# A change to a kernel

A Trainium2 kernel in raw Bass for eight cores. Each change is traced through the code before it is run; then its result is given, and at the end why.

## The inputs

From the reference program:

~~~python
kernel_name = 'mk_conv_attn_hybrid_d2_conv_nchw512_59d656'
~~~

The reference program's inputs, by name, type and shape, before any split over the cores:

~~~text
x: float32 [8, 512, 32, 32]
L0_conv_gn_w: float32 [512]
L0_conv_gn_b: float32 [512]
L0_conv_w_qkv: float32 [1536, 512]
L0_conv_b_qkv: float32 [1536]
L0_conv_w_proj: float32 [512, 512]
L0_conv_b_proj: float32 [512]
L1_attn_W_qkv: float32 [1536, 512]
L1_attn_b_qkv: float32 [1536]
L1_attn_W_out: float32 [512, 512]
L1_attn_b_out: float32 [512]
L1_ffn_qidx: int32 [512, 512]
L1_ffn_scales: float32 [4096]
L1_ffn_W: float32 [512, 512]
~~~

## The kernel

This version passes the check below. Parts that the changes do not touch are left out, as marked.

~~~python
from contextlib import ExitStack
import concourse.bass as bass
import numpy as np
from concourse import mybir
F32 = mybir.dt.float32
F32R = mybir.dt.float32r
I32 = mybir.dt.int32
ALU = mybir.AluOpType
ACT = mybir.ActivationFunctionType
AX_X = mybir.AxisListType.X
CORES = 8
P = 128
C, L = 512, 1024
CH = C // P
HEADS = 8
HD = C // HEADS
PAIRS = HEADS // 2
HALF = 512
SC = L // P
UNITS = PAIRS * SC
GROUPS = 32
GN_EPS = 1e-5
LN_EPS = 1e-5
NF4_BLOCK = 64
HI, LO = 0, 1
ALL_PASSES = (0, 1, 2)
SPLITS = ((HI, HI), (LO, HI), (HI, LO))
Q_SCALE = HD ** -0.5
NF4 = (-1.0, -0.6961928009986877, -0.5250730514526367, -0.39491748809814453, -0.28444138169288635,
       -0.18477343022823334, -0.09105003625154495, 0.0, 0.07958029955625534, 0.16093020141124725,
       0.24611230194568634, 0.33791524171829224, 0.44070982933044434, 0.5626170039176941,
       0.7229568362236023, 1.0)
QK_ORDER = [("K", 0, 0), ("Q", 0, 0), ("Q", 0, 1), ("K", 0, 1)]
QK_ORDER += [(kind, pair, half) for pair in range(1, PAIRS) for half in range(2) for kind in ("Q", "K")]
FIRST, SECOND, WHOLE = (0, 1), (2, 3), (0, 1, 2, 3)
PROLOGUE = QK_ORDER[:4] + [("V", 0)]
FILL = {
# ... lines 38 to 50 left out
W_MEAN_AT = (25, 26)
for _half, _k in enumerate(W_MEAN_AT):
    FILL[_k] = [(("W", _half), WHOLE)]
FILL_USERS = [(t, n % 4) for n, t in enumerate(PROLOGUE)]
_full = len(PROLOGUE)
for _k in sorted(FILL):
# ... lines 57 to 59 left out
        elif 0 in _chunks:
            FILL_USERS.append((_t, _full % 2))
            _full += 1
FILL_BANK = dict(FILL_USERS)
def fill_bank_user_before(tile):
    n = [t for t, _ in FILL_USERS].index(tile)
    earlier = [t for t, bank in FILL_USERS[:n] if bank == FILL_BANK[tile]]
    return earlier[-1] if earlier else None
def finished(k, place):
    return [t for t, chunks in FILL.get(k, [])[place:place + 1] if CH - 1 in chunks]
NF4_COUNTS = dict(enumerate((4, 2, 2, 3, 3, 2, 2, 2, 3, 3, 3, 3, 3, 2, 2, 2, 3, 2, 3, 3, 3, 2, 1, 1, 2, 2, 1), start=5))
NF4_STEPS, _done = {}, 0
for _k, _count in NF4_COUNTS.items():
    NF4_STEPS[_k] = range(_done, _done + _count)
    _done += _count
assert _done == len(NF4) * CH
NF4_ADDS = (len(NF4) - 1) * CH
W_SUM = {11: [(0, 1)], 13: [(0, 2)], 15: [(0, 3)], 17: [(1, 1)], 19: [(1, 2)], 21: [(1, 3)]}
W_CENTRE = {26: [(0, 0), (0, 1)], 27: [(0, 2), (0, 3)], 28: [(1, 0), (1, 1)], 29: [(1, 2), (1, 3)]}
W_HI = {29: (0,), 30: (1,), 31: (2, 3)}
EARLY_H = {29: 0, 30: 1}
WP_LO = {4 + c: c for c in range(CH)}
MAIN = ([("H", j) for j in range(8)] + [("K", n) for n in range(SC)] + [("V", n) for n in range(SC)]
        + [("WF", 0), ("WF", 1)] + [("M", p) for p in range(PAIRS)] + [("WF", 2), ("WF", 3)]
        + [("A", c) for c in range(CH)] + [("O", j) for j in range(8)] + [("Y", j) for j in range(8)])
MAIN_BANK = {t: n % 4 for n, t in enumerate(MAIN)}
LAST_PARTS = (slice(0, HALF // 2), slice(HALF // 2, HALF))
WARM_UP = 5
def program(nc, x, w_qk, w_v, w_proj, b_v0, vectors0, group_mean,
            w_kv, w_q, w_out, w_ffn, qidx, scales, b_k1, b_v1, vectors1, consts, out):
    with ExitStack() as ctx:
        def sem(name):
            return ctx.enter_context(nc.semaphore(name))
        KB = 1024
        base = -(-nc.sbuf_base // 32) * 32
        room = nc.sbuf_usable_end - base
        def place(name, at, shape, dt=F32):
            size = int(np.prod(shape[1:])) * 4
            assert at * KB + size <= room, (name, at * KB + size, room)
            return nc.alloc_sbuf_tensor_at(name, shape, dt, offset=base + int(at * KB))
# ... lines 100 to 112 left out
        nf4_q = place("nf4_q", 64, [P, CH, C], I32)
        nf4_w = place("nf4_w", 72, [P, CH, C])
# ... lines 115 to 130 left out
        raw_p = place("raw_p", 160, [P, CH, C])
        raw_qk = place("raw_qk", 176, [P, PAIRS, CH, 2 * P])
        a_sb = place("a_sb", 160, [P, 2, CH, L], F32R)
        a_whole = place("a_whole", 176, [P, CH, L])
        wffn = place("wffn", 160, [P, 2, CH, C], F32R)
        wlora = place("wlora", 176, [P, 2, CH, C], F32R)
        t2_split = place("t2_split", 160, [P, 2, CH, L], F32R)
        vs = place("vs", 192, [P, 2, 2 * HD])
        ones = place("ones", 192, [P, P], F32R)
        nf4_pick = place("nf4_pick", 193, [P, 4, C])
        bk_rows = place("bk_rows", 193, [P, C])
        bv1_rows = place("bv1_rows", 195, [P, C])
        ctx_sb = place("ctx_sb", 197, [P, PAIRS, P])
        k_max_run = place("k_max_run", 199, [P, C])
        bv0_rows = place("bv0_rows", 201, [P, C])
        total = place("total", 201, [P, HALF])
        w_total = [total, place("w_total1", 188, [P, HALF])]
        totals = [total, place("total1", 197, [P, HALF])]
        ob_parts = place("ob_parts", 193, [P, C])
        gmat = place("gmat", 203, [P, P])
        cst = place("cst", 203.5, [P, 3, P])
        MEAN_OF, ONES, IDENT = range(3)
        small_at = [205.0]
        def small(name, shape):
            at = small_at[0]
            small_at[0] += -(-int(np.prod(shape[1:])) * 4 // 32) * 32 / KB
            return place(name, at, shape)
        bias0 = small("bias0", [P, 5, CH])
        BQ, BK, BP, GW, GB = range(5)
        bias1 = small("bias1", [P, 2, CH])
        BQ1, BO1 = range(2)
        bq_scaled = small("bq_scaled", [P, CH])
        neg_half = small("neg_half", [P, CH])
        nf4_scale = small("nf4_scale", [P, CH, C // NF4_BLOCK])
        neg_max, row_sum, inv_sum = (small(n, [P, 2, 2]) for n in ("neg_max", "row_sum", "inv_sum"))
        st = small("st", [P, CH, 2, 6])
        mv = small("mv", [P, CH, 2])
        (g_mean, dev, dev2, spread, g_var, g_rstd, g_scale, g_tmp, g_shift, wl_sum, wl_mean, wq_sum, wq_mean, k_max,
         k_inv, m_bias, ob) = (small(n, [P, CH]) for n in (
             "g_mean", "dev", "dev2", "spread", "g_var", "g_rstd", "g_scale", "g_tmp", "g_shift", "wl_sum", "wl_mean",
             "wq_sum", "wq_mean", "k_max", "k_inv", "m_bias", "ob"))
        var_eps = small("var_eps", [P, 4, 4])
        rstd = small("rstd", [P, 4, 4])
        vec_split = place("vec_split", small_at[0], [P, 2, 4], F32R)
        s_ps = [ctx.enter_context(nc.psum_tensor(f"scores{h}", [P, L], F32)) for h in range(2)]
        pv_ps = ctx.enter_context(nc.psum_tensor("pv_ps", [P, L], F32))
        fill_ps = [ctx.enter_context(nc.psum_tensor(f"fill{i}", [P, HALF], F32)) for i in range(2)]
# ... lines 178 to 190 left out
        nf4_q_loaded, nf4_scale_loaded, wkv_loaded, rows1_loaded = (sem(n) for n in (
            "nf4_q_loaded", "nf4_scale_loaded", "wkv_loaded", "rows1_loaded"))
# ... lines 193 to 199 left out
            "wqk_hi", "wqk_split", "wv_hi", "wv_split", "wp_hi", "wp_split"))
        ready = {k: sem(f"{k}_tile_ready") for k in ("QK", "V", "W")}
        evacuated = {k: sem(f"{k}_tile_evacuated") for k in ("QK", "V", "W")}
        qk_tile_hi = sem("qk_tile_hi")
        scores_ready, max_ready, exp_done = ([sem(f"{n}{h}") for h in range(2)] for n in (
            "scores_ready", "max_ready", "exp_done"))
        inv_ready, vs_ready, pv_done, a_raw, a_hi, a_done = (sem(n) for n in (
            "inv_ready", "vs_ready", "pv_done", "a_raw", "a_hi", "a_done"))
        a_last = sem("a_last")
        nf4_picked, nf4_added, nf4_scaled = sem("nf4_picked"), sem("nf4_added"), sem("nf4_scaled")
        w_summed, wkv_hi, wkv_split = (sem(n) for n in ("w_summed", "wkv_hi", "wkv_split"))
        made = {k: sem(f"l1_{k}_made") for k in ("H", "K", "V", "WF", "M", "A", "O", "Y")}
        left = {k: sem(f"l1_{k}_left_psum") for k in ("H", "K", "V", "WF", "M", "A", "O", "Y")}
        t_hi, t_lo, t2_ready, t2_hi, t2_lo = (sem(n) for n in ("t_hi", "t_lo", "t2_ready", "t2_hi", "t2_lo"))
        ob_parted, total_ready, mean_ready, centred, squared, sq_total_ready = (sem(n) for n in (
            "ob_parted", "total_ready", "mean_ready", "centred", "squared", "sq_total_ready"))
        var_ready, eps_added, rstd_ready, diag_ready, rows_ready, rows_copied = (sem(n) for n in (
            "var_ready", "eps_added", "rstd_ready", "diag_ready", "rows_ready", "rows_copied"))
        max_taken, max_turned, k_max_ready, k_diag_ready, k_max_rows, k_shifted, k_exp = (sem(n) for n in (
# ... lines 219 to 230 left out
        def cols(half):
            return slice(half * HALF, (half + 1) * HALF)
        def tile_count(t):
            if t[0] in "QK":
                return "QK", QK_ORDER.index(t) + 1
            return t[0], t[1] + 1
        def left_fill_bank(t):
            kind, n = tile_count(t)
            return evacuated[kind], n * (CH if kind == "W" else 1)
        block = ctx.enter_context(nc.Block())
        @block.sync
        def _(sp):
            def copy_k(pair, half):
                sp.wait_ge(evacuated["QK"], tile_count(("K", pair, half))[1])
                c = cols(half)
                sp.dma_start(kk[64:128, 0, :, c].bitcast(F32), kk[0:64, 0, :, c].bitcast(F32)).then_inc(k_copied[half], 16)
                sp.dma_start(kk[0:64, 1, :, c].bitcast(F32), kk[64:128, 1, :, c].bitcast(F32)).then_inc(k_copied[half], 16)
# ... lines 248 to 265 left out
            sp.wait_ge(ready["V"], SC)
            sp.dma_start(nf4_q[:, :, :], qidx).then_inc(nf4_q_loaded, 16)
            sp.dma_start(nf4_scale[:, :, :], scales).then_inc(nf4_scale_loaded, 16)
            copy_k(1, 0)
            copy_k(1, 1)
            sp.wait_ge(ready["QK"], 8)
            sp.dma_start(wkv_raw[:, :, :], w_kv).then_inc(wkv_loaded, 16)
            for pair in range(2, PAIRS):
                for half in range(2):
                    copy_k(pair, half)
            sp.wait_ge(ready["QK"], 16)
            for i in range(CH):
                sp.dma_start(x_res[:, i, :], x[:, i, :]).then_inc(res_loaded[i], 16)
            sp.wait_ge(nf4_added, NF4_ADDS)
            sp.dma_start(bk_rows[:, :], b_k1.partition_broadcast(P)).then_inc(rows1_loaded, 16)
            sp.dma_start(bv1_rows[:, :], b_v1.partition_broadcast(P)).then_inc(rows1_loaded, 16)
            sp.wait_ge(wkv_split, CH)
            sp.dma_start(wffn_raw[:, :, :], w_ffn).then_inc(wffn_loaded, 16)
            sp.dma_start(wq[:, :, :], w_q).then_inc(wq_loaded, 16)
            sp.wait_ge(wl_hi, 1)
            sp.wait_ge(wl_split, 1)
            sp.dma_start(wo_raw[:, :, :], w_out).then_inc(wo_loaded, 16)
            for j in range(8):
                o, half = j % CH, j // CH
                for n, part in enumerate(LAST_PARTS if j == 7 else [slice(0, HALF)]):
                    sp.wait_ge(left["Y"], j + n + 1)
                    sp.dma_start(out[:, o, cols(half)][:, part], tok[:, o, cols(half)][:, part]).then_inc(stored, 16)
            sp.wait_ge(stored, 16 * 9)
        @block.tensor
        def _(pe):
            def split_product(out_ps, stationary, moving, steps=None, before_chunk=None):
                all_steps = [(c, a, m) for c in range(CH) for a, m in SPLITS]
                chunk = None
                for k in steps or range(len(all_steps)):
                    c, a, m = all_steps[k]
                    if before_chunk and c != chunk:
                        before_chunk(c)
                    chunk = c
                    mm = pe.matmul(out_ps, stationary(a, c), moving(m, c), start=(k == 0), stop=(k == len(all_steps) - 1))
                return mm
            def steps_of(chunks, passes=ALL_PASSES):
                return [len(SPLITS) * c + n for c in chunks for n in passes]
            def fill_tile(t, chunks, passes=ALL_PASSES):
                bank = tile_ps[FILL_BANK[t]]
                if 0 in chunks and 0 in passes and (before := fill_bank_user_before(t)):
                    pe.wait_ge(*left_fill_bank(before))
                steps = steps_of(chunks, passes)
                def input_ready(c, half):
                    if t in PROLOGUE:
                        pe.wait_ge(xn_hi, CH * half + c + 1)
                        if 2 in passes:
                            pe.wait_ge(xn_lo[c % 2], 2 * half + c // 2 + 1)
# ... lines 318 to 347 left out
            def values(k):
                pair, s = k // SC, k % SC
                pe.wait_ge(vs_ready, k + 1)
                for half in range(2):
                    if k == 0:
                        pe.wait_ge(evacuated["QK"], 4)
                    elif s == 0:
                        pe.wait_ge(a_raw, 2 * (pair - 1) + half + 1)
                    for h in range(2):
                        mm = pe.matmul(pv_ps[64 * h:64 * h + 64, cols(half)], vs[:, k % 2, h * HD:(h + 1) * HD],
                                       probs[:, k % 2, h, cols(half)], start=(s == 0), stop=(s == SC - 1))
                mm.then_inc(pv_done, 1)
            def main_bank(t):
                n = MAIN.index(t)
                if n >= 4:
                    kind, j = MAIN[n - 4]
                    pe.wait_ge(left[kind], j + 1)
                return main_ps[MAIN_BANK[t]]
# ... lines 366 to 405 left out
            def mean(job):
                pe.wait_ge(total_ready, job + 1)
                if job == 0:
                    pe.wait_ge(exp_done[1], UNITS)
                elif job == 2:
                    pe.wait_ge(rows_copied, 2)
                else:
                    pe.wait_ge(centred, CH * job)
                pe.matmul(rows_ps, cst[:, MEAN_OF, :], totals[job % 2][:, :], start=True, stop=True).then_inc(mean_ready, 1)
            def variance(job):
                pe.wait_ge(sq_total_ready, job + 1)
                for n in range(4):
                    mm = pe.matmul(var_ps[:, job, n:n + 1], totals[job % 2][:, n * P:(n + 1) * P], cst[:, MEAN_OF, 0:1], start=True, stop=True)
                mm.then_inc(var_ready, 1)
            def rows_of_diagonal(out_ps):
                for part in (HI, LO):
                    mm = pe.matmul(out_ps, ones[:, :], diag[:, part, :, :].rearrange("p a n -> p (a n)"), start=(part == HI),
                                   stop=(part == LO))
                return mm
            def rstd_to_rows(job):
                pe.wait_ge(diag_ready, job + 1)
                if job == 0:
                    pe.wait_ge(centred, CH * 2)
                elif job == 1:
                    pe.wait_ge(rows_copied, job)
                if job == 0:
                    pe.wait_ge(ones_made, 1)
                rows_of_diagonal(rstd_ps[job]).then_inc(rows_ready, 1)
            def tokens_product(kind, n, chunks):
                bank = main_bank((kind, n)) if 0 in chunks else main_ps[MAIN_BANK[kind, n]]
                pe.wait_ge(t_lo, CH * (n // 4 + 1))
                if kind == "K" and n == 0:
                    pe.wait_ge(wkv_split, CH)
                at = 0 if kind == "K" else C
                mm = split_product(bank, lambda a, c: t_split[:, a, c, n * P:(n + 1) * P], lambda m, c: wkv[:, m, c, at:at + C],
                                   steps_of(chunks))
                if CH - 1 in chunks:
                    mm.then_inc(made[kind], 1)
            def context(n):
                pe.wait_ge(left["V"], n + 1)
                pe.wait_ge(k_exp, n + 1)
                for p in range(PAIRS):
                    for h in range(2):
                        d = (2 * p + h) * HD
                        mm = pe.matmul(ctx_ps[64 * h:64 * h + 64, p, :], ke[:, n, d:d + HD], v1[:, n % 4, 2 * p + h, :],
                                       start=(n == 0 and p == 0), stop=(n == SC - 1), skip_group_check=True)
                mm.then_inc(ctx_made, 1)
            def ffn_matrix(d):
                bank = main_bank(("WF", d))
                if d == 0:
                    pe.wait_ge(wl_split, 1)
                    pe.wait_ge(wffn_split, 1)
                split_product(bank, lambda a, m: wlora[:, a, m, d * P:(d + 1) * P], lambda b, m: wffn[:, b, m, :])\
                    .then_inc(made["WF"], 1)
            def context_matrix(p):
                bank = main_bank(("M", p))
                pe.wait_ge(ctx_done, 1)
                pe.wait_ge(wq_centred, CH)
                pe.matmul(bank, ctx_sb[:, p, :], wq[:, p, :], start=True, stop=True).then_inc(made["M"], 1)
            def query_bias():
                for p in range(PAIRS):
                    mm = pe.matmul(vec_ps[:, 0, p:p + 1], ctx_sb[:, p, :], bias1[:, BQ1, p:p + 1], start=True, stop=True)
                mm.then_inc(mb_made, 1)
            def output_bias():
                pe.wait_ge(ob_parted, PAIRS)
                for o in range(CH):
                    mm = pe.matmul(vec_ps[:, 1, o:o + 1], ob_parts[:, o * P:(o + 1) * P], cst[:, ONES, 0:1], start=True, stop=True)
                mm.then_inc(ob_made, 1)
            def attention_matrix(c):
                bank = main_bank(("A", c))
                if c == 0:
                    pe.wait_ge(wo_split, 1)
                split_product(bank, lambda a, p: m1[:, a, p, c * P:(c + 1) * P], lambda m, p: wo[:, m, p, :],
                              before_chunk=(lambda p: pe.wait_ge(left["M"], p + 1)) if c == 0 else None).then_inc(made["A"], 1)
            def attention_out(j, chunks):
                o, half = j % CH, j // CH
                bank = main_bank(("O", j)) if 0 in chunks else main_ps[MAIN_BANK["O", j]]
                mm = split_product(bank, lambda a, c: a_mat[:, a, c, o * P:(o + 1) * P], lambda m, c: t_split[:, m, c, cols(half)],
                                   steps_of(chunks), (lambda c: pe.wait_ge(left["A"], c + 1)) if j == 0 else None)
                if CH - 1 in chunks:
                    mm.then_inc(made["O"], 1)
# ... lines 487 to 570 left out
        def _(act):
            def split_qk_weights(pair):
                act.wait_ge(qk_loaded[pair], 16)
                for n, scale in ((0, Q_SCALE), (P, 1.0)):
                    nc.scalar.activation(wqk[pair][:, HI, :, n:n + P], raw_qk[:, pair, :, n:n + P], ACT.Copy, scale=scale)\
                        .then_inc(qk_hi, 1)
# ... lines 577 to 594 left out
            def attention_hi(pair):
                act.wait_ge(pv_done, SC * (pair + 1))
                if pair == 0:
                    act.wait_ge(wp_split, CH)
                    act.wait_ge(qk_split, 2 * PAIRS)
                if pair < PAIRS - 1:
                    for half in range(2):
                        nc.scalar.activation(a_whole[:, pair, cols(half)], pv_ps[:, cols(half)], ACT.Copy).then_inc(a_raw, 1)
                else:
                    for half in range(2):
                        nc.scalar.activation(a_sb[:, HI, pair, cols(half)], pv_ps[:, cols(half)], ACT.Copy).then_inc(a_hi, 1)
            def attention_hi_of_raw(pair):
                for half in range(2):
                    act.wait_ge(a_raw, 2 * pair + half + 1)
                    nc.scalar.activation(a_sb[:, HI, pair, cols(half)], a_whole[:, pair, cols(half)], ACT.Copy).then_inc(a_hi, 1)
# ... lines 610 to 645 left out
            def token_hi(j):
                o, half = j % CH, j // CH
                act.wait_ge(left["H"], j + 1)
                nc.scalar.activation(t_split[:, HI, o, cols(half)], tok[:, o, cols(half)], ACT.Copy).then_inc(t_hi, 1)
            def square(job):
                for c in range(CH):
                    act.wait_ge(centred, CH * job + c + 1)
                    nc.scalar.activation(centred_t[:, c, :], centred_t[:, c, :], ACT.Square).then_inc(squared, 1)
            def copy_rows(job):
                act.wait_ge(rows_ready, job + 1)
                nc.scalar.activation(rstd_rows[job // 2][:, cols(job % 2)], rstd_ps[job], ACT.Copy).then_inc(rows_copied, 1)
            def matrix_hi(kind, n, dst, signal):
                act.wait_ge(made[kind], n + 1)
                nc.scalar.activation(dst[:, HI, n, :], main_ps[MAIN_BANK[kind, n]], ACT.Copy).then_inc(signal, 1)
            def row_sums(weights, sums, summed):
                for c in range(CH):
                    nc.scalar.activation(weights[:, c, :], weights[:, c, :], ACT.Copy, accum_out=sums[:, c:c + 1]).then_inc(summed, 1)
# ... lines 663 to 674 left out
            copy_rows(0)
            act.wait_ge(nf4_scaled, 1)
            row_sums(nf4_w, wl_sum, wl_summed)
            copy_rows(1)
            act.wait_ge(wl_centred, CH)
            nc.scalar.activation(wlora[:, HI, :, :], nf4_w[:, :, :], ACT.Copy).then_inc(wl_hi, 1)
            act.wait_ge(wq_loaded, 16)
            row_sums(wq, wq_sum, wq_summed)
# ... lines 683 to 696 left out
            def token2_hi(j):
                o, half = j % CH, j // CH
                act.wait_ge(t2_ready, j + 1)
                nc.scalar.activation(t2_split[:, HI, o, cols(half)], tok[:, o, cols(half)], ACT.Copy).then_inc(t2_hi, 1)
# ... lines 701 to 709 left out
        def _(dve):
            def split_qk_weights(pair):
                for n in range(2):
                    dve.wait_ge(qk_hi, 2 * pair + n + 1)
                    at = slice(n * P, (n + 1) * P)
                    hi, lo, raw = wqk[pair][:, HI, :, at].bitcast(F32), wqk[pair][:, LO, :, at], raw_qk[:, pair, :, at]
                    nc.vector.scalar_tensor_tensor(out=lo, in0=raw, scalar=(Q_SCALE, 1.0)[n], in1=hi, op0=ALU.mult,
                                                   op1=ALU.subtract).then_inc(qk_split, 1)
            def qk_tile(t):
# ... lines 719 to 721 left out
                for h in range(2):
# ... lines 723 to 728 left out
                    ins = nc.vector.scalar_tensor_tensor(out=dst, in0=ps[rows, :], scalar=add, in1=hi.bitcast(F32),
                                                         op0=ALU.add, op1=ALU.subtract)
                ins.then_inc(evacuated["QK"], 1)
            def v_tile(t):
                s = t[1]
                dve.wait_ge(ready["V"], s + 1)
                if s == 0:
                    dve.wait_ge(bv0_loaded, 16)
                    dve.wait_ge(wv_split, CH)
                nc.vector.tensor_tensor(v_sb[:, s, :], tile_ps[FILL_BANK[t]], bv0_rows[:, :], ALU.add)\
                    .then_inc(evacuated["V"], 1)
            def evacuate(tiles):
                for t in tiles:
                    if t[0] == "V":
                        v_tile(t)
                    elif t[0] in "QK":
                        qk_tile(t)
            def maximum(k, h):
                dve.wait_ge(scores_ready[h], k + 1)
                nc.vector.tensor_reduce(neg_max[:, k % 2, h:h + 1], s_ps[h][:, :], AX_X, ALU.max, negate=True)\
                    .then_inc(max_ready[h], 1)
            def nf4_step(step):
                level, quarter = step // CH, step % CH
                if step == 0:
                    dve.wait_ge(nf4_q_loaded, 16)
                add = step - CH
                if add >= 4:
                    dve.wait_ge(nf4_added, add - 3)
                dst = nf4_w[:, quarter, :] if level == 0 else nf4_pick[:, add % 4, :]
                nc.vector.tensor_scalar(dst, nf4_q[:, quarter, :], float(level), NF4[level], ALU.is_equal, ALU.mult)\
                    .then_inc(nf4_picked, 1)
            def w_sum(half, c):
                if c == 1:
                    dve.wait_ge(wkv_loaded, 16)
                    if half == 0:
                        dve.wait_ge(evacuated["V"], SC)
                    else:
                        dve.wait_ge(qk_split, 2 * PAIRS)
                else:
                    dve.wait_ge(w_summed, 3 * half + c - 1)
                nc.vector.tensor_tensor(w_total[half][:, :], wkv_raw[:, 0, cols(half)] if c == 1 else w_total[half][:, :],
                                        wkv_raw[:, c, cols(half)], ALU.add).then_inc(w_summed, 1)
            def w_centre(half, c):
                dve.wait_ge(ready["W"], half + 1)
                part = wkv_raw[:, c, cols(half)]
                nc.vector.tensor_tensor(part, part, tile_ps[FILL_BANK["W", half]], ALU.subtract)\
                    .then_inc(evacuated["W"], 1)
            nc.vector.memset(neg_half[:, :], -0.5).then_inc(const_made, 1)
            for i in range(CH):
                for half in range(2):
                    dve.wait_ge(x_loaded[i][half], 16)
                    nc.vector.bn_stats(st[:, i, half, :], x_in[:, i, cols(half)]).then_inc(stats_done, 1)
                dve.wait_ge(stats_done, 2 * (i + 1))
                ins = nc.vector.bn_aggr(mv[:, i, :], st[:, i, :, :])
            ins.then_inc(gn_chain, 1)
            dve.wait_ge(gn_tile, 1)
            nc.vector.tensor_tensor(dev[:, :], mv[:, :, 0], s_ps[0][:, 0:CH], ALU.subtract).then_inc(gn_chain, 1)
            nc.vector.tensor_copy(g_mean[:, :], s_ps[0][:, 0:CH]).then_inc(gn_chain, 1)
            dve.wait_ge(gn_chain, 2)
            nc.vector.tensor_tensor(dev2[:, :], dev[:, :], dev[:, :], ALU.mult).then_inc(gn_chain, 1)
            dve.wait_ge(gn_chain, 4)
            nc.vector.tensor_tensor(spread[:, :], dev2[:, :], mv[:, :, 1], ALU.add).then_inc(gn_chain, 1)
            dve.wait_ge(const_loaded, 32)
            nc.vector.tensor_scalar(bq_scaled[:, :], bias0[:, BQ, :], Q_SCALE, None, ALU.mult).then_inc(const_made, 1)
            nc.vector.tensor_tensor(g_tmp[:, :], g_mean[:, :], bias0[:, GW, :], ALU.mult).then_inc(gn_chain, 1)
            dve.wait_ge(gn_tile, 2)
            nc.vector.tensor_scalar(g_var[:, :], s_ps[1][:, 0:CH], GN_EPS, None, ALU.add).then_inc(gn_chain, 1)
            split_qk_weights(0)
            dve.wait_ge(gn_power, 1)
            nc.vector.tensor_tensor(g_tmp[:, :], g_tmp[:, :], g_rstd[:, :], ALU.mult).then_inc(gn_chain, 1)
            nc.vector.tensor_tensor(g_scale[:, :], g_rstd[:, :], bias0[:, GW, :], ALU.mult).then_inc(gn_chain, 1)
            dve.wait_ge(gn_chain, 9)
            nc.vector.tensor_tensor(g_shift[:, :], bias0[:, GB, :], g_tmp[:, :], ALU.subtract).then_inc(gn_chain, 1)
            dve.wait_ge(gn_chain, 10)
            for half in range(2):
                for c in range(CH):
                    nc.vector.tensor_scalar(xn_scaled[:, c, cols(half)], x_in[:, c, cols(half)], g_scale[:, c:c + 1],
                                            g_shift[:, c:c + 1], ALU.mult, ALU.add).then_inc(x_scaled, 1)
                    if c % 2 == 1:
                        dve.wait_ge(x_scaled, CH * half + c)
                        dve.wait_ge(xn_hi, CH * half + c)
                        nc.vector.tensor_tensor(xn[:, LO, c - 1, cols(half)], xn_scaled[:, c - 1, cols(half)], xn[:, HI, c - 1, cols(half)].bitcast(F32), ALU.subtract)\
                            .then_inc(xn_lo[0], 1)
            evacuate(PROLOGUE)
            for k in range(UNITS):
                maximum(k, 0)
                maximum(k, 1)
                evacuate(finished(k, 0))
                for step in NF4_STEPS.get(k, ()):
                    nf4_step(step)
                for half, c in W_SUM.get(k, ()):
                    w_sum(half, c)
                for half, c in W_CENTRE.get(k, ()):
                    w_centre(half, c)
                for h in range(2):
                    dve.wait_ge(exp_done[h], k + 1)
                if k >= 2:
                    dve.wait_ge(vs_ready, k - 1)
                nc.vector.reciprocal(inv_sum[:, k % 2, :], row_sum[:, k % 2, :]).then_inc(inv_ready, 1)
# ... lines 828 to 835 left out
            def token(j):
                o, half = j % CH, j // CH
                dve.wait_ge(made["H"], j + 1)
                dve.wait_ge(res_loaded[o], 16)
                nc.vector.scalar_tensor_tensor(out=tok[:, o, cols(half)], in0=main_ps[MAIN_BANK["H", j]],
                                               scalar=bias0[:, BP, o:o + 1], in1=x_res[:, o, cols(half)],
                                               op0=ALU.add, op1=ALU.add).then_inc(left["H"], 1)
            def token_lo(j):
                o, half = j % CH, j // CH
                dve.wait_ge(t_hi, j + 1)
                nc.vector.tensor_tensor(t_split[:, LO, o, cols(half)], tok[:, o, cols(half)],
                                        t_split[:, HI, o, cols(half)].bitcast(F32), ALU.subtract).then_inc(t_lo, 1)
            def centre(job):
                dve.wait_ge(mean_ready, job + 1)
                if job > 0:
                    dve.wait_ge(sq_total_ready, job)
                for c in range(CH):
                    nc.vector.tensor_tensor(centred_t[:, c, :], tok[:, c, cols(job % 2)], rows_ps, ALU.subtract)\
                        .then_inc(centred, 1)
            def add_eps(job):
                dve.wait_ge(var_ready, job + 1)
                nc.vector.tensor_scalar(var_eps[:, job, :], var_ps[:, job, :], LN_EPS, None, ALU.add).then_inc(eps_added, 1)
            def identity_times(vec, n):
                nc.vector.tensor_copy(vec_split[:, HI, :], vec).then_inc(vec_hi, 1)
                dve.wait_ge(vec_hi, n + 1)
                nc.vector.tensor_tensor(vec_split[:, LO, :], vec, vec_split[:, HI, :].bitcast(F32), ALU.subtract).then_inc(vec_lo, 1)
                dve.wait_ge(vec_lo, n + 1)
                return nc.vector.tensor_tensor(diag[:, :, :, :].rearrange("p s a n -> p (s a) n"),
                                               cst[:, IDENT, :].unsqueeze(1).to_broadcast([P, 8, P]),
                                               vec_split[:, :, :].bitcast(F32).rearrange("p s a -> p (s a)").unsqueeze(2)
                                               .to_broadcast([P, 8, P]), ALU.mult)
            def rstd_diagonal(job):
                dve.wait_ge(rstd_ready, job + 1)
                if job == 2:
                    dve.wait_ge(k_max_rows, 1)
                elif job > 0:
                    dve.wait_ge(rows_ready, job)
                identity_times(rstd[:, job, :], job if job < 2 else job + 1).then_inc(diag_ready, 1)
            def keys(n):
# ... lines 875 to 878 left out
                nc.vector.scalar_tensor_tensor(out=ke[:, n, :], in0=main_ps[MAIN_BANK["K", n]], scalar=rstd[:, n // 4, n % 4:n % 4 + 1],
                                               in1=bk_rows[:, :], op0=ALU.mult, op1=ALU.add).then_inc(left["K"], 1)
                if n > 0:
                    dve.wait_ge(left["K"], n + 1)
# ... lines 883 to 886 left out
            def vals(n):
                dve.wait_ge(made["V"], n + 1)
                if n == 0:
                    dve.wait_ge(ones_set, 1)
                elif n >= 4:
                    dve.wait_ge(ctx_made, n - 3)
                nc.vector.scalar_tensor_tensor(out=v1[:, n % 4, :, 0:HD],
                                               in0=main_ps[MAIN_BANK["V", n]].rearrange("p (h d) -> p h d", d=HD),
                                               scalar=rstd[:, n // 4, n % 4:n % 4 + 1],
                                               in1=bv1_rows[:, :].rearrange("p (h d) -> p h d", d=HD),
                                               op0=ALU.mult, op1=ALU.add).then_inc(left["V"], 1)
            def shift_keys(n):
                dve.wait_ge(k_max_rows, 1)
                nc.vector.tensor_tensor(ke[:, n, :], ke[:, n, :], kmax_ps, ALU.subtract).then_inc(k_shifted, 1)
            def matrix_lo(kind, n, dst, signal):
                dve.wait_ge(signal, n + 1)
                nc.vector.tensor_tensor(dst[:, LO, n, :], main_ps[MAIN_BANK[kind, n]], dst[:, HI, n, :].bitcast(F32),
                                        ALU.subtract).then_inc(left[kind], 1)
# ... lines 905 to 996 left out
            for o in range(CH):
                nc.vector.tensor_scalar(tok[:, o, :], tok[:, o, :], ob[:, o:o + 1], None, ALU.add).then_inc(biased, 1)
            for c in range(1, CH):
                matrix_lo("A", c, a_mat, a_mat_hi)
            def token2(j):
                o, half = j % CH, j // CH
                dve.wait_ge(made["O"], j + 1)
                dve.wait_ge(rows_copied, half + 1)
                if j >= 4:
                    dve.wait_ge(t2_ready, j - 3)
                nc.vector.tensor_tensor(scaled[:, j % 4, :], main_ps[MAIN_BANK["O", j]], rstd_rows[0][:, cols(half)], ALU.mult)\
                    .then_inc(left["O"], 1)
                dve.wait_ge(left["O"], j + 1)
                dve.wait_ge(biased, CH)
                part = tok[:, o, cols(half)]
                nc.vector.tensor_tensor(part, scaled[:, j % 4, :], part, ALU.add).then_inc(t2_ready, 1)
            def token2_lo(j):
                o, half = j % CH, j // CH
                dve.wait_ge(t2_hi, j + 1)
                nc.vector.tensor_tensor(t2_split[:, LO, o, cols(half)], tok[:, o, cols(half)],
                                        t2_split[:, HI, o, cols(half)].bitcast(F32), ALU.subtract).then_inc(t2_lo, 1)
            def result(j):
# ... lines 1019 to 1025 left out
                for n, (ps, part) in enumerate(parts):
                    dve.wait_ge(made["Y"], j + n + 1)
                    nc.vector.tensor_tensor(scaled[:, j % 4, part], ps, rstd_rows[1][:, cols(half)][:, part],
                                            ALU.mult).then_inc(scaled_ready, 1)
                    dve.wait_ge(scaled_ready, j + n + 1)
                    tokens = tok[:, o, cols(half)][:, part]
                    nc.vector.tensor_tensor(tokens, scaled[:, j % 4, part], tokens, ALU.add).then_inc(left["Y"], 1)
            token2(0)
            token2(1)
# ... lines 1035 to 1060 left out
        def _(pool):
            def power(dst, src):
                return nc.gpsimd.tensor_tensor(dst, src, neg_half[:, :], ALU.pow)
            pool.wait_ge(const_made, 1)
            pool.wait_ge(gn_chain, 7)
            power(g_rstd[:, :], g_var[:, :]).then_inc(gn_power, 1)
            for half in range(2):
                for c in range(1, CH, 2):
                    pool.wait_ge(x_scaled, CH * half + c + 1)
                    pool.wait_ge(xn_hi, CH * half + c + 1)
                    nc.gpsimd.tensor_tensor(xn[:, LO, c, cols(half)], xn_scaled[:, c, cols(half)], xn[:, HI, c, cols(half)].bitcast(F32), ALU.subtract)\
                        .then_inc(xn_lo[1], 1)
            for c in range(CH):
                pool.wait_ge(wv_hi, c + 1)
                nc.gpsimd.tensor_tensor(wv[:, LO, c, :], raw_v[:, c, :], wv[:, HI, c, :].bitcast(F32), ALU.subtract)\
                    .then_inc(wv_split, 1)
            def attention_lo(pair, half):
                pool.wait_ge(a_hi, 2 * pair + half + 1)
                nc.gpsimd.tensor_tensor(a_sb[:, LO, pair, cols(half)], a_whole[:, pair, cols(half)],
                                        a_sb[:, HI, pair, cols(half)].bitcast(F32), ALU.subtract).then_inc(a_done, 1)
            def w_lo(c):
                pool.wait_ge(wkv_hi, c + 1)
                nc.gpsimd.tensor_tensor(wkv[:, LO, c, :], wkv_raw[:, c, :], wkv[:, HI, c, :].bitcast(F32), ALU.subtract)\
                    .then_inc(wkv_split, 1)
            for k in range(UNITS):
                pair, s = k // SC, k % SC
                pool.wait_ge(inv_ready, k + 1)
                if pair == 0:
                    pool.wait_ge(evacuated["V"], s + 1)
                if k >= 2:
                    pool.wait_ge(pv_done, k - 1)
                nc.gpsimd.tensor_tensor(vs[:, k % 2, :].rearrange("p (h d) -> p h d", h=2),
                                        v_sb[:, s, pair * P:(pair + 1) * P].rearrange("p (h d) -> p h d", h=2),
                                        inv_sum[:, k % 2, :].unsqueeze(2).to_broadcast([P, 2, HD]), ALU.mult).then_inc(vs_ready, 1)
                for step in NF4_STEPS.get(k, ()):
                    add = step - CH
                    if add < 0:
                        continue
                    pool.wait_ge(nf4_picked, step + 1)
                    if add >= CH:
                        pool.wait_ge(nf4_added, add - CH + 1)
                    part = nf4_w[:, step % CH, :]
                    nc.gpsimd.tensor_tensor(part, part, nf4_pick[:, add % 4, :], ALU.add).then_inc(nf4_added, 1)
                if k in WP_LO:
                    c = WP_LO[k]
                    pool.wait_ge(wp_hi, 1)
                    nc.gpsimd.tensor_tensor(wp[:, LO, c, :], raw_p[:, c, :], wp[:, HI, c, :].bitcast(F32), ALU.subtract)\
                        .then_inc(wp_split, 1)
                if k > SC and k % SC in (3, 4):
                    attention_lo(k // SC - 1, k % SC - 3)
            for c in range(CH - 1):
                w_lo(c)
            def add_chunk(job, squares, c):
                half, buffer, before = job % 2, totals[job % 2], 4 * (job // 2) + (2 if squares else 0)
                if squares:
                    pool.wait_ge(squared, CH * job + c + 1)
                    if c == 1:
                        pool.wait_ge(mean_ready, job + 1)
                else:
                    pool.wait_ge(left["H"] if job < 2 else t2_ready, CH * half + c + 1)
                    if c == 1 and job == 0:
                        pool.wait_ge(ready["W"], 2)
                    elif c == 1 and job > 1:
                        pool.wait_ge(var_ready, job - 1)
                        pool.wait_ge(mb_made, 1)
                if c > 1:
                    pool.wait_ge(pool_sum[half], before + c - 1)
                done = pool_sum[half] if c < CH - 1 else (sq_total_ready if squares else total_ready)
                part = [centred_t[:, i, :] if squares else tok[:, i, cols(half)] for i in (0, c)]
                nc.gpsimd.tensor_tensor(buffer[:, :], part[0] if c == 1 else buffer[:, :], part[1], ALU.add).then_inc(done, 1)
            def reciprocal_deviation(job):
                pool.wait_ge(eps_added, job + 1)
                power(rstd[:, job, :], var_eps[:, job, :]).then_inc(rstd_ready, 1)
            def sums(job, squares):
                for c in range(1, CH):
                    add_chunk(job, squares, c)
            def norm_statistics(first):
                sums(first, True)
                sums(first + 1, False)
                reciprocal_deviation(first)
                sums(first + 1, True)
                reciprocal_deviation(first + 1)
            pool.wait_ge(nf4_added, NF4_ADDS)
            sums(0, False)
            w_lo(CH - 1)
            norm_statistics(0)
            pool.wait_ge(left["H"], 8)
            nc.gpsimd.memset(v1[:, :, :, HD:HD + 1], 1.0).then_inc(ones_set, 1)
            pool.wait_ge(var_ready, 2)
            nc.gpsimd.memset(ctx_sb[:, :, :], 0.0).then_inc(ctx_cleared, 1)
            pool.wait_ge(nf4_scale_loaded, 16)
            blocks = nf4_w[:, :, :].rearrange("p c (k n) -> p (c k) n", n=NF4_BLOCK)
            nc.gpsimd.tensor_tensor(blocks, blocks, nf4_scale[:, :, :].rearrange("p c k -> p (c k)").unsqueeze(2)
                                    .to_broadcast([P, CH * C // NF4_BLOCK, NF4_BLOCK]), ALU.mult).then_inc(nf4_scaled, 1)
            pool.wait_ge(wffn_hi, 1)
            nc.gpsimd.tensor_tensor(wffn[:, LO, :, :], wffn_raw[:, :, :], wffn[:, HI, :, :].bitcast(F32), ALU.subtract)\
                .then_inc(wffn_split, 1)
            pool.wait_ge(wl_hi, 1)
            nc.gpsimd.tensor_tensor(wlora[:, LO, :, :], nf4_w[:, :, :], wlora[:, HI, :, :].bitcast(F32), ALU.subtract)\
                .then_inc(wl_split, 1)
            pool.wait_ge(wo_hi, 1)
            nc.gpsimd.tensor_tensor(wo[:, LO, :, :], wo_raw[:, :, :], wo[:, HI, :, :].bitcast(F32), ALU.subtract)\
                .then_inc(wo_split, 1)
            sums(2, False)
            norm_statistics(2)
def kernel(**inputs):
    import concourse.bacc as bacc
    from concourse.bass_utils import run_bass_kernel_spmd
    def chunked(m):
        return np.ascontiguousarray(m.reshape(-1, P, m.shape[-1]).transpose(1, 0, 2))
    def columns(*vectors):
        return np.ascontiguousarray(np.stack([v.reshape(CH, P).T for v in vectors], axis=1))
# ... lines 1173 to 1202 left out
    args = [nc.dram_tensor(k, v.shape, mybir.dt.from_np(v.dtype), kind="ExternalInput").ap() for k, v in in_maps[0].items()]
    args.append(nc.dram_tensor("out_0", (P, CH, L), F32, kind="ExternalOutput").ap())
# ... lines 1205 to 1209 left out
~~~

## The check

Each version is built for the chip and then run in the instruction-level simulator with its race detector on. The run must end, and the outputs must be finite and agree with the reference within bounds. A version can fail by a data race, a semaphore race, a deadlock, NaN or inf, wrong values, a read of memory that it has not written, or a refusal by the build. The simulator fills memory that was never written with NaN and refuses most reads of bytes that still belong to an earlier tile. The race detector takes semaphore waits and drains, with what follows from them, as order. Queue order serves between TensorE's matmuls and transposes, except in the row-tile case below; on another engine it does not order a compute instruction's write after an earlier compute instruction's read, whatever the distance. It also counts as data races, when nothing orders them, two engines on one PSUM bank and 32-partition quadrant, reads included; two matmuls from different row tiles of one tiling mode into one bank and quadrant; and two Pool instructions in which different Q7 cores both read or both write the same 16 partitions, the cores being counted from each operand's start partition. A wait on an engine's compute instruction covers its earlier compute instructions. Most reads of SBUF or PSUM bytes last written under another tensor's name are refused, padding included.

## Change 1, to the kernel above

~~~diff
--- before.py
+++ after.py
@@ -67,13 +67,15 @@
     return earlier[-1] if earlier else None
 def finished(k, place):
     return [t for t, chunks in FILL.get(k, [])[place:place + 1] if CH - 1 in chunks]
-NF4_COUNTS = dict(enumerate((4, 2, 2, 3, 3, 2, 2, 2, 3, 3, 3, 3, 3, 2, 2, 2, 3, 2, 3, 3, 3, 2, 1, 1, 2, 2, 1), start=5))
-NF4_STEPS, _done = {}, 0
-for _k, _count in NF4_COUNTS.items():
-    NF4_STEPS[_k] = range(_done, _done + _count)
-    _done += _count
-assert _done == len(NF4) * CH
-NF4_ADDS = (len(NF4) - 1) * CH
+NF4_LINES = ((6, "A"), (8, "B"), (4, "A"), (10, "B"), (2, "A"), (12, "B"), (0, "A"), (14, "B"))
+NF4_SLOT = (None, 3, 0, 1, 2, 0, 1, 2)
+PIECES = len(NF4_LINES)
+NF4_SLOPE = tuple(float(np.float32(NF4[first + 1] - NF4[first])) for first, _ in NF4_LINES)
+NF4_TOTAL = PIECES * CH
+NF4_PER_UNIT, NF4_FIRST_UNIT = 2, 5
+def nf4_steps(k):
+    at = (k - NF4_FIRST_UNIT) * NF4_PER_UNIT
+    return range(max(at, 0), max(0, min(at + NF4_PER_UNIT, NF4_TOTAL)))
 W_SUM = {11: [(0, 1)], 13: [(0, 2)], 15: [(0, 3)], 17: [(1, 1)], 19: [(1, 2)], 21: [(1, 3)]}
 W_CENTRE = {26: [(0, 0), (0, 1)], 27: [(0, 2), (0, 3)], 28: [(1, 0), (1, 1)], 29: [(1, 2), (1, 3)]}
 W_HI = {29: (0,), 30: (1,), 31: (2, 3)}
@@ -137,7 +139,7 @@
         t2_split = place("t2_split", 160, [P, 2, CH, L], F32R)
         vs = place("vs", 192, [P, 2, 2 * HD])
         ones = place("ones", 192, [P, P], F32R)
-        nf4_pick = place("nf4_pick", 193, [P, 4, C])
+        nf4_line = place("nf4_line", 193, [P, 4, C])
         bk_rows = place("bk_rows", 193, [P, C])
         bv1_rows = place("bv1_rows", 195, [P, C])
         ctx_sb = place("ctx_sb", 197, [P, PAIRS, P])
@@ -161,6 +163,7 @@
         BQ1, BO1 = range(2)
         bq_scaled = small("bq_scaled", [P, CH])
         neg_half = small("neg_half", [P, CH])
+        nf4_zero = small("nf4_zero", [P, 1])
         nf4_scale = small("nf4_scale", [P, CH, C // NF4_BLOCK])
         neg_max, row_sum, inv_sum = (small(n, [P, 2, 2]) for n in ("neg_max", "row_sum", "inv_sum"))
         st = small("st", [P, CH, 2, 6])
@@ -206,7 +209,7 @@
         inv_ready, vs_ready, pv_done, a_raw, a_hi, a_done = (sem(n) for n in (
             "inv_ready", "vs_ready", "pv_done", "a_raw", "a_hi", "a_done"))
         a_last = sem("a_last")
-        nf4_picked, nf4_added, nf4_scaled = sem("nf4_picked"), sem("nf4_added"), sem("nf4_scaled")
+        nf4_lined, nf4_folded, nf4_scaled, nf4_zero_set = (sem(n) for n in ("nf4_lined", "nf4_folded", "nf4_scaled", "nf4_zero_set"))
         w_summed, wkv_hi, wkv_split = (sem(n) for n in ("w_summed", "wkv_hi", "wkv_split"))
         made = {k: sem(f"l1_{k}_made") for k in ("H", "K", "V", "WF", "M", "A", "O", "Y")}
         left = {k: sem(f"l1_{k}_left_psum") for k in ("H", "K", "V", "WF", "M", "A", "O", "Y")}
@@ -276,7 +279,7 @@
             sp.wait_ge(ready["QK"], 16)
             for i in range(CH):
                 sp.dma_start(x_res[:, i, :], x[:, i, :]).then_inc(res_loaded[i], 16)
-            sp.wait_ge(nf4_added, NF4_ADDS)
+            sp.wait_ge(nf4_folded, NF4_TOTAL)
             sp.dma_start(bk_rows[:, :], b_k1.partition_broadcast(P)).then_inc(rows1_loaded, 16)
             sp.dma_start(bv1_rows[:, :], b_v1.partition_broadcast(P)).then_inc(rows1_loaded, 16)
             sp.wait_ge(wkv_split, CH)
@@ -747,16 +750,30 @@
                 dve.wait_ge(scores_ready[h], k + 1)
                 nc.vector.tensor_reduce(neg_max[:, k % 2, h:h + 1], s_ps[h][:, :], AX_X, ALU.max, negate=True)\
                     .then_inc(max_ready[h], 1)
-            def nf4_step(step):
-                level, quarter = step // CH, step % CH
+            def nf4_fold(step):
+                c, j = step // PIECES, step % PIECES
                 if step == 0:
-                    dve.wait_ge(nf4_q_loaded, 16)
-                add = step - CH
-                if add >= 4:
-                    dve.wait_ge(nf4_added, add - 3)
-                dst = nf4_w[:, quarter, :] if level == 0 else nf4_pick[:, add % 4, :]
-                nc.vector.tensor_scalar(dst, nf4_q[:, quarter, :], float(level), NF4[level], ALU.is_equal, ALU.mult)\
-                    .then_inc(nf4_picked, 1)
+                    dve.wait_ge(nf4_zero_set, 1)
+                table = nf4_w[:, c, :]
+                upper = nf4_line[:, NF4_SLOT[1], :]
+                if j == PIECES - 1:
+                    dve.wait_ge(nf4_folded, step)
+                    nc.vector.scalar_tensor_tensor(out=table, in0=table, scalar=0.0, in1=upper, op0=ALU.min, op1=ALU.add)\
+                        .then_inc(nf4_folded, 1)
+                    return
+                first, part = NF4_LINES[j + 1]
+                line = nf4_line[:, NF4_SLOT[j + 1], :]
+                dve.wait_ge(nf4_lined, PIECES * c + j + 2)
+                if part == "B":
+                    if j > 0:
+                        dve.wait_ge(nf4_folded, step - 1)
+                    before = nf4_zero[:, 0:1].to_broadcast([P, C]) if j == 0 else upper
+                    ins = nc.vector.scalar_tensor_tensor(out=upper, in0=line, scalar=NF4[first], in1=before, op0=ALU.add, op1=ALU.max)
+                else:
+                    if j > 1:
+                        dve.wait_ge(nf4_folded, step - 1)
+                    ins = nc.vector.scalar_tensor_tensor(out=table, in0=line, scalar=NF4[first], in1=table, op0=ALU.add, op1=ALU.min)
+                ins.then_inc(nf4_folded, 1)
             def w_sum(half, c):
                 if c == 1:
                     dve.wait_ge(wkv_loaded, 16)
@@ -774,6 +791,7 @@
                 nc.vector.tensor_tensor(part, part, tile_ps[FILL_BANK["W", half]], ALU.subtract)\
                     .then_inc(evacuated["W"], 1)
             nc.vector.memset(neg_half[:, :], -0.5).then_inc(const_made, 1)
+            nc.vector.memset(nf4_zero[:, :], 0.0).then_inc(nf4_zero_set, 1)
             for i in range(CH):
                 for half in range(2):
                     dve.wait_ge(x_loaded[i][half], 16)
@@ -814,8 +832,8 @@
                 maximum(k, 0)
                 maximum(k, 1)
                 evacuate(finished(k, 0))
-                for step in NF4_STEPS.get(k, ()):
-                    nf4_step(step)
+                for step in nf4_steps(k - 1):
+                    nf4_fold(step)
                 for half, c in W_SUM.get(k, ()):
                     w_sum(half, c)
                 for half, c in W_CENTRE.get(k, ()):
@@ -1078,6 +1096,21 @@
                 pool.wait_ge(a_hi, 2 * pair + half + 1)
                 nc.gpsimd.tensor_tensor(a_sb[:, LO, pair, cols(half)], a_whole[:, pair, cols(half)],
                                         a_sb[:, HI, pair, cols(half)].bitcast(F32), ALU.subtract).then_inc(a_done, 1)
+            def nf4_line_of(step):
+                c, j = step // PIECES, step % PIECES
+                first, slope = NF4_LINES[j][0], NF4_SLOPE[j]
+                if NF4_LINES[j] == (6, "A"):
+                    first = 7
+                if step == 0:
+                    pool.wait_ge(nf4_q_loaded, 16)
+                if j == 1 and c > 0:
+                    pool.wait_ge(nf4_folded, PIECES * c)
+                elif 2 <= j <= 4 and c > 0:
+                    pool.wait_ge(nf4_folded, PIECES * (c - 1) + j + 3)
+                elif j > 4:
+                    pool.wait_ge(nf4_folded, PIECES * c + j - 3)
+                dst = nf4_w[:, c, :] if NF4_SLOT[j] is None else nf4_line[:, NF4_SLOT[j], :]
+                nc.gpsimd.tensor_scalar(dst, nf4_q[:, c, :], -float(first), slope, ALU.add, ALU.mult).then_inc(nf4_lined, 1)
             def w_lo(c):
                 pool.wait_ge(wkv_hi, c + 1)
                 nc.gpsimd.tensor_tensor(wkv[:, LO, c, :], wkv_raw[:, c, :], wkv[:, HI, c, :].bitcast(F32), ALU.subtract)\
@@ -1092,15 +1125,8 @@
                 nc.gpsimd.tensor_tensor(vs[:, k % 2, :].rearrange("p (h d) -> p h d", h=2),
                                         v_sb[:, s, pair * P:(pair + 1) * P].rearrange("p (h d) -> p h d", h=2),
                                         inv_sum[:, k % 2, :].unsqueeze(2).to_broadcast([P, 2, HD]), ALU.mult).then_inc(vs_ready, 1)
-                for step in NF4_STEPS.get(k, ()):
-                    add = step - CH
-                    if add < 0:
-                        continue
-                    pool.wait_ge(nf4_picked, step + 1)
-                    if add >= CH:
-                        pool.wait_ge(nf4_added, add - CH + 1)
-                    part = nf4_w[:, step % CH, :]
-                    nc.gpsimd.tensor_tensor(part, part, nf4_pick[:, add % 4, :], ALU.add).then_inc(nf4_added, 1)
+                for step in nf4_steps(k):
+                    nf4_line_of(step)
                 if k in WP_LO:
                     c = WP_LO[k]
                     pool.wait_ge(wp_hi, 1)
@@ -1140,7 +1166,6 @@
                 reciprocal_deviation(first)
                 sums(first + 1, True)
                 reciprocal_deviation(first + 1)
-            pool.wait_ge(nf4_added, NF4_ADDS)
             sums(0, False)
             w_lo(CH - 1)
             norm_statistics(0)
@@ -1149,6 +1174,7 @@
             pool.wait_ge(var_ready, 2)
             nc.gpsimd.memset(ctx_sb[:, :, :], 0.0).then_inc(ctx_cleared, 1)
             pool.wait_ge(nf4_scale_loaded, 16)
+            pool.wait_ge(nf4_folded, NF4_TOTAL)
             blocks = nf4_w[:, :, :].rearrange("p c (k n) -> p (c k) n", n=NF4_BLOCK)
             nc.gpsimd.tensor_tensor(blocks, blocks, nf4_scale[:, :, :].rearrange("p c k -> p (c k)").unsqueeze(2)
                                     .to_broadcast([P, CH * C // NF4_BLOCK, NF4_BLOCK]), ALU.mult).then_inc(nf4_scaled, 1)
~~~

### Trace

1. The diff, hunk by hunk.
- Constants: `NF4_COUNTS`, `NF4_STEPS` and `NF4_ADDS` go. `NF4_LINES` (8 pieces), `NF4_SLOT`, `NF4_SLOPE`, `NF4_TOTAL` = 32 and `nf4_steps(k)` (2 per unit from unit 5) arrive.
- Placement: `nf4_pick` becomes `nf4_line`, same 193 KiB and shape. `nf4_zero` [P, 1] enters the small area.
- Semaphores: `nf4_lined`, `nf4_folded` and `nf4_zero_set` replace `nf4_picked` and `nf4_added`.
- SP: the wait before the `bk_rows` DMA is now `nf4_folded` >= 32.
- Vector: `nf4_step` becomes `nf4_fold`, run for `nf4_steps(k - 1)`. A memset of `nf4_zero` is added.
- Pool: `nf4_line_of` runs for `nf4_steps(k)` after the `vs` product. The wait before `sums(0, False)` goes, and one on `nf4_folded` comes before the block scaling.

2. Do the eight lines rebuild the table? A lines are combined by min, B lines by max with 0, and the last fold computes min(table, 0) + upper.
- q=6: piece 0 gives (6-7)*0.09105 = -0.09105. Line 4 gives -0.0851 and line 2 about -0.0045, so the min is right.
- q=3: line 2 gives -0.3949, against -0.384, -0.364 and -0.089 from the others. Right.
- q=0: -1, against -0.785 from line 2.
- q=7: piece 0 gives exactly 0, line 4 gives 0.0146, and line 8 gives -0.0018, so upper is 0.
- q=9: line 8 gives 0.1609 and line 10 gives 0.1543.
- q=13: line 12 gives 0.5626 and line 14 gives 0.446.
- q=15: line 14 gives 1.0.

Piece 0 is never given an addend, and with `first = 7` its addend is NF4[7] = 0. The arithmetic holds to rounding.

3. Space. The small area in bytes: 96 + 32 + 32 + 32 + 32 (`nf4_zero`) + 128 + 96 + 192 + 32 + 17*32 = 544 + 64 + 64 = 1344, then `vec_split` 32, in all 1376. The end is 205*1024 + 1376 = 211296 against 212992 for 208 KiB, before the base offset. The base is not printed; the growth is 32 bytes out of a 1696-byte margin on that figure.

4. Operand legality. Pool's `tensor_scalar` reads int32 SBUF and writes fp32 SBUF, with no PSUM operand. The vector `scalar_tensor_tensor` has two SBUF inputs that both start at partition 0, so the quadrant rule for two SBUF inputs in the Trainium skill's VectorE page is met. `nf4_zero` is written by the vector memset and read in fold 0 of each c. Its first read follows `dve.wait_ge(nf4_zero_set, 1)`.

5. Slot reuse by Pool. Is a slot overwritten before its fold has read it?
- Line j=5 at c=0 (slot 0) waits for folded >= 2. Line 2 used slot 0 and is folded by step 1, count 2. Right.
- Line j=2 at c=1 waits for folded >= 5. Slot 0 was last read for line 5 by fold 4, count 5. Right.
- Line j=1 at c=1 waits for folded >= 8, after fold 7 read `upper`. Right.

These reuses are ordered.

6. Vector read-after-write. Fold 2 (B) waits for folded >= 1, covering fold 0, which wrote `upper`. Fold 3 (A) waits for folded >= 2, covering fold 1, which wrote the table. Fold 7 waits for folded >= 7. No unsynchronised chain remains.

7. The removed Pool wait. `total1` at 197 KiB overlays slot 2 of `nf4_line`. Pool writes it in job 1, after waits on `left["H"]`, which the vector engine increments after its whole unit loop. A wait on an engine's compute instruction covers its earlier compute instructions, so every fold is covered. `bk_rows` has its SP wait, and `k_max_run` (slot 3's bytes) comes after PE's `t_lo` waits, which cover the folds too. No race follows from this removal.

8. Do the counts in the unit loop let both engines advance? Pool at unit k begins with `pool.wait_ge(inv_ready, k + 1)` and only then runs `for step in nf4_steps(k)`.
- Pool unit 5: at = 0, lines 0 and 1, leaving `nf4_lined` at 2.
- Pool unit 6: lines 2 and 3, only after `inv_ready` >= 7.

The vector engine at unit k runs the folds of `nf4_steps(k - 1)` before `nc.vector.reciprocal(...).then_inc(inv_ready, 1)`.
- Vector unit 5: `nf4_steps(4)` has at = -2, giving range(0, 0), which is empty. The reciprocal takes `inv_ready` to 6, and Pool unit 5 proceeds.
- Vector unit 6: `nf4_steps(5)` = steps 0 and 1.

9. Fold 0: c=0, j=0, waits `nf4_lined` >= PIECES*0 + 0 + 2 = 2. Pool unit 5 supplies it. Fold 1: c=0, j=1, which takes `NF4_LINES[2]` and waits `nf4_lined` >= 0 + 1 + 2 = 3. The third line is step 2, which Pool issues only in unit 6, behind `inv_ready` >= 7. The seventh increment of `inv_ready` is the reciprocal of vector unit 6, which stands after fold 1 on the same queue.

10. Could anything else break that cycle? The only printed increment of `nf4_lined` is in `nf4_line_of`, called only from the unit loop. The only printed increment of `inv_ready` is the reciprocal, once per unit. The wait value 3 is also a true need, since fold 1 reads slot 0, which line 2 fills. The one-unit lag covers lines up to index 2k-11, while an odd fold other than j=7 needs index 2k-10. So the vector engine waits on Pool and Pool waits on the vector engine, on every schedule. PE then stops at `vs_ready` >= 7 in `values(6)`.

11. Later places, had unit 6 been passed: unit 7 would need line 4 for fold 3 with only lines 0 to 3 issued, the same shape. Unit 9 (folds 6 and 7) would be served, since fold 6 waits for 8 and fold 7 waits only on `nf4_folded`. The last trip, unit 21 with folds 30 and 31, needs 32 lines, all issued by unit 20.

12. Weighing. The table arithmetic, slot reuse, aliases and operand rules close. The circular wait in unit 6 is certain and comes before any output is stored. The forecast is a deadlock: the vector engine held at `nf4_lined` >= 3, Pool at `inv_ready` >= 7.

Verdict before the run: it deadlocks (chance of passing: 2 in 100).

### Result

The version deadlocked.

~~~text
DeadlockException: Deadlock detected!
simulate(): machine quiescent with 22 timeline(s) still parked — deadlock:
  Core 0: DVE waits for PL, PL waits for DVE.
  Core 0: DVE is stuck at I-2669 (TensorScalarPtr, kernel.py:775): nf4_lined (Sem165) is 2 and must be >= 3. PL I-3446 (TensorScalarPtr, kernel.py:1113) would add 1, but comes 2 instructions after I-3444, where PL is stuck; 29 more instructions would add to it.
  Core 0: PL is stuck at I-3444 (EventSemaphore, just before kernel.py:1125): inv_ready (Sem158) is 6 and must be >= 7. DVE I-2673 (Reciprocal, kernel.py:845) would add 1, but comes 2 instructions after I-2669, where DVE is stuck; 25 more instructions would add to it.
  Core 0: ACT is stuck at I-2139 (EventSemaphore, just before kernel.py:630): max_ready0 (Sem154) is 7 and must be >= 8. DVE I-2675 (TensorReduce, kernel.py:751) would add 1, but comes 3 instructions after I-2669, where DVE is stuck; 24 more instructions would add to it.
  Core 0: SP is stuck at I-174 (DMACopy, kernel.py:249): QK_tile_evacuated (Sem148) is 7 and m
~~~

## Trying a fix

Steps 8 to 10 found this: in unit 6, `nf4_lined` is 2 where fold 1 needs 3, and `inv_ready` is 6 where Pool needs 7. Odd folds need a line one unit fresher than the lag supplies, so a second unit of lag must cover unit 7's like case too.

~~~diff
--- before.py
+++ after.py
@@ -833,5 +833,5 @@
                 maximum(k, 1)
                 evacuate(finished(k, 0))
-                for step in nf4_steps(k - 1):
+                for step in nf4_steps(k - 2):
                     nf4_fold(step)
                 for half, c in W_SUM.get(k, ()):
~~~

Vector unit k now folds 2k-14 and 2k-13, needing lines up to 2k-12, which Pool issues in unit k-1. The risk is the reverse wait. Pool's waits for j > 4 need folds of vector unit k at the latest, before its reciprocal. Those at j = 1 (Pool units 9, 13, 17) need fold 7 of the column, in vector unit k+1, whose lines are already issued. Fold 31 falls in unit 22. Left-out aliases remain the main doubt. Chance of passing: 90 in 100.

The patched version passed the check.

The pass confirms that a second unit of lag removes the cycle; the patched version was not run on a chip. No wait is dropped, and the lines that a unit's folds need are now issued before Pool waits for that unit's `inv_ready`, so it cures the fault. Even folds, already served, also move back a unit. "Odd folds need a line" is too wide: fold 7 has only `dve.wait_ge(nf4_folded, step)`. "Fold 7 of the column" is the preceding column's.

## Why change 1 failed

The rule comes from the code: each wait's only printed supplier stands behind the other wait, so no schedule frees either. Before the change the vector engine was the producer. It issued its picks ahead of the unit's reciprocal, and Pool consumed them behind that signal, so for the picks need and signal ran the same way; its own waits on `nf4_added`, for the slots, ran the other way but asked only for adds of earlier units. A chip would hang too, since the Trainium skill's page on debugging hangs lists an unsatisfiable set of semaphore waits as a cause. That is not run.

The trace in hindsight. The forecast was right. Step 9 decided it, and step 10 turned it into a certainty by naming the sole printed suppliers; its general form (lines up to index 2k-11 available, 2k-10 needed) recounts correctly. The pass of the patched version supports, in the simulator, the closings on table arithmetic, slot reuse, aliases and space in steps 2 to 7, since the lines they rest on are unchanged there, apart from the unit in which a fold runs. That PE halts in `values(6)` is not visible in the printed part of the message and is likely only. Step 3 left the base offset open because its value is not printed.

To carry over. When producer and consumer steps move into paired per-unit loops on two engines, compute for each unit the highest item the consumer waits for and the highest item the producer has issued before it waits on that unit's own signal. An offset such as `j + 2` in a wait can use up a one-unit lag.
